# Finer-grained hand-offs between engines in the edge prologue, the node-degree counts and the token-routing stage

A Trainium2 kernel in raw Bass, reviewed for correctness before it was run.

## The reference

~~~python
import numpy as np
import jax
import jax.numpy as jnp
def _softmax(x, axis=-1):
    return jax.nn.softmax(x, axis=axis)
def _gelu(x):
    return jax.nn.gelu(x, approximate=True)
def _silu(x):
    return jax.nn.silu(x)
def _sigmoid(x):
    return jax.nn.sigmoid(x)
def _layernorm(x, axis=-1, eps=1e-05):
    m = jnp.mean(x, axis=axis, keepdims=True)
    v = jnp.var(x, axis=axis, keepdims=True)
    return (x - m) / jnp.sqrt(v + eps)
def _scatter_add(tgt, idx, src, axis=0):
    return tgt.at[idx].add(src)
def _segment_sum(src, seg, n):
    return jax.ops.segment_sum(src, seg, n)
kernel_name = 'mk_gnn_ffn_d1_gnn_r8_1ee2d4'
def setup_inputs(seed: int=0):
    np.random.seed(seed)
    _w = jnp.asarray
    def _rec_inputs():
        import jax
        import jax.numpy as jnp
        _gk = jax.random.key(seed)
        x = -0.0002117 + 1 * jax.random.normal(jax.random.fold_in(_gk, 1), (1250, 512), jnp.float32)
        _s = jax.random.randint(jax.random.fold_in(_gk, 2), (20000,), 0, 1250, jnp.int32)
        _d = jax.random.randint(jax.random.fold_in(_gk, 3), (20000,), 0, 1250, jnp.int32)
        _loop = jnp.arange(1250, dtype=jnp.int32)
        src = jnp.concatenate([_s, _d, _loop])
        dst = jnp.concatenate([_d, _s, _loop])
        _o = jnp.argsort(dst, stable=True)
        src = src[_o]
        dst = dst[_o]
        return (x, src, dst)
    x, src, dst = _rec_inputs()
    def _L0_gnn_setup():
        import jax, jax.numpy as jnp
        import numpy as np
        N = 6250
        IN_CH = 512
        OUT_CH = 512
        DEG = 32
        E = N * DEG
        key = jax.random.key(seed)
        kx, kwc, kwn, kb, ke = jax.random.split(key, 5)
        x = jax.random.normal(kx, (N, IN_CH), dtype=jnp.float32)
        bound = 1.0 / np.sqrt(IN_CH)
        wc = jax.random.uniform(kwc, (IN_CH, OUT_CH), minval=-bound, maxval=bound, dtype=jnp.float32)
        wn = jax.random.uniform(kwn, (IN_CH, OUT_CH), minval=-bound, maxval=bound, dtype=jnp.float32)
        bias = jax.random.uniform(kb, (OUT_CH,), minval=-bound, maxval=bound, dtype=jnp.float32)
        src = jnp.repeat(jnp.arange(N, dtype=jnp.int64), DEG)
        dst = jax.random.randint(ke, (E,), 0, N, dtype=jnp.int64)
        edge_index = jnp.stack([src, dst], axis=0)
        return {'x': x, 'wc': wc, 'wn': wn, 'bias': bias, 'edge_index': edge_index}
    _L0_gnn_all = _L0_gnn_setup()
    _L0_gnn_in = {k: v for k, v in _L0_gnn_all.items() if k in ('wc', 'wn', 'bias')}
    del _L0_gnn_all
    def _L0_ffn_setup():
        import jax, jax.numpy as jnp
        import numpy as np
        B, S, H, E, F = (4, 256, 512, 8, 512)
        key = jax.random.key(seed)
        k = jax.random.split(key, 7)
        x = jax.random.normal(k[0], (B, S, H), dtype=jnp.float32)
        Wr = jax.random.normal(k[1], (H, E), dtype=jnp.float32) / np.sqrt(H)
        br = jnp.zeros((E,), dtype=jnp.float32)
        W1 = jax.random.normal(k[2], (E, H, F), dtype=jnp.float32) / np.sqrt(H)
        b1 = jnp.zeros((E, F), dtype=jnp.float32)
        W2 = jax.random.normal(k[3], (E, F, H), dtype=jnp.float32) / np.sqrt(F)
        b2 = jnp.zeros((E, H), dtype=jnp.float32)
        return {'x': x, 'Wr': Wr, 'br': br, 'W1': W1, 'b1': b1, 'W2': W2, 'b2': b2}
    _L0_ffn_all = _L0_ffn_setup()
    _L0_ffn_in = {k: v for k, v in _L0_ffn_all.items() if k in ('Wr', 'br', 'W1', 'b1', 'W2', 'b2')}
    del _L0_ffn_all
    return {'x': x, 'src': src, 'dst': dst, 'L0_gnn_wc': _L0_gnn_in['wc'], 'L0_gnn_wn': _L0_gnn_in['wn'], 'L0_gnn_bias': _L0_gnn_in['bias'], 'L0_ffn_Wr': _L0_ffn_in['Wr'], 'L0_ffn_br': _L0_ffn_in['br'], 'L0_ffn_W1': _L0_ffn_in['W1'], 'L0_ffn_b1': _L0_ffn_in['b1'], 'L0_ffn_W2': _L0_ffn_in['W2'], 'L0_ffn_b2': _L0_ffn_in['b2']}
def reference(x, src, dst, L0_gnn_wc, L0_gnn_wn, L0_gnn_bias, L0_ffn_Wr, L0_ffn_br, L0_ffn_W1, L0_ffn_b1, L0_ffn_W2, L0_ffn_b2):
    import jax
    import jax.numpy as jnp
    def _L0_gnn_ref(x, wc, wn, bias, edge_index):
        import jax, jax.numpy as jnp
        import numpy as np
        N = 6250
        IN_CH = 512
        OUT_CH = 512
        DEG = 32
        E = N * DEG
        alpha = x @ wc
        beta = x @ wn
        src, dst = (edge_index[0], edge_index[1])
        sums = jax.ops.segment_sum(beta[dst], src, num_segments=x.shape[0])
        counts = jax.ops.segment_sum(jnp.ones_like(src, dtype=beta.dtype), src, num_segments=x.shape[0])
        gamma = sums / counts[:, None]
        return alpha + gamma + bias
    def _L0_ffn_ref(x, Wr, br, W1, b1, W2, b2):
        import jax, jax.numpy as jnp
        import numpy as np
        B, S, H, E, F = (4, 256, 512, 8, 512)
        b, s, h = x.shape
        xt = x.reshape(-1, h)
        logits = xt @ Wr + br
        probs = jax.nn.softmax(logits, axis=-1)
        G = jnp.max(probs, axis=-1)
        idx = jnp.argmax(probs, axis=-1)
        h1 = jax.nn.relu(jnp.einsum('nh,ehf->nef', xt, W1) + b1)
        eo = jnp.einsum('nef,efh->neh', h1, W2) + b2
        Eout = jnp.take_along_axis(eo, idx[:, None, None], axis=1)[:, 0, :]
        y = G[:, None] * Eout
        return y.reshape(b, s, h)
    edge_index = jnp.stack([src, dst])
    x = x + _L0_gnn_ref(_layernorm(x, axis=-1), L0_gnn_wc, L0_gnn_wn, L0_gnn_bias, edge_index)
    x = x + _L0_ffn_ref(_layernorm(x, axis=-1)[None], L0_ffn_Wr, L0_ffn_br, L0_ffn_W1, L0_ffn_b1, L0_ffn_W2, L0_ffn_b2)[0]
    return x
_drawn_inputs = setup_inputs
def setup_inputs(seed=0):
    import zlib
    import numpy as np
    out = dict(_drawn_inputs(seed))
    spreads = {'L0_ffn_br': (0.0, 0.1), 'L0_ffn_b1': (0.0, 0.348), 'L0_ffn_b2': (0.0, 0.1)}
    factors = {}
    for name, (base, spread) in spreads.items():
        noise = np.random.default_rng([zlib.crc32(name.encode()), seed]).standard_normal(out[name].shape)
        drawn = base * np.exp(spread * noise) if base else spread * noise
        out[name] = jnp.asarray(drawn.astype(out[name].dtype))
    for name, factor in factors.items():
        out[name] = (out[name] * factor).astype(out[name].dtype)
    return out
~~~

## The kernel before

This version passed the check below.

Parts that the change does not touch are left out, as marked.

~~~python
import numpy as np
import concourse.bass as bass
from concourse import mybir
from contextlib import ExitStack
P = 128
H = 512
KC = H // P
N = 1250
E_EDGES = 41250
NEXP = 8
NT = -(-N // P)
LAST = N - (NT - 1) * P
NS = NT * P
ET = -(-E_EDGES // P)
TPC = 33
ETP = NT * TPC
GRP = 3
NG = TPC // GRP
SB = NT
MARGIN = 12
WIN = 28
WC = WIN * SB
QN = 32
QB = P // QN
QC = QN * SB
ROW = H + 2
TOKT = (N - NEXP) // P + NEXP
SLOTS = TOKT * P
PAD_SRC, PAD_DST = 16384, 8192
N_PAD_EDGES = ETP * P - E_EDGES
EPS = 1e-5
HB = NT // 2
TURN = 4
ROUNDS = -(-SB // TURN)
NPAY = 6
AHEAD = 4
ADJ_EXACT = 2048
ACT_TILES = [r for r in range(TPC) if (r + 1) * 16 // TPC > r * 16 // TPC]
ACT_TILES_0 = [r for r in range(TPC) if r % 5]
BASE = [P * r // TPC - MARGIN for r in range(TPC)]
def segments(r):
    out, d = [], BASE[r]
# ... lines 43 to 48 left out
OPEN = {}
CLOSE = {}
# ... lines 51 to 54 left out
T_ID = 0
T_TRI = T_ID + P
T_IOTA = T_TRI + P
T_BASE = T_IOTA + WC
T_PAD = T_BASE + ETP
T_PAY = T_PAD + NT
T_PLACE = T_PAY + NT * NPAY
T_KMOD = T_PLACE + NT * NEXP
T_DIFF = T_KMOD + 1
T_TRI8 = T_DIFF + P
T_COLS = T_TRI8 + NEXP * NEXP
T_WIDE = HB * P
# ... lines 67 to 96 left out
def build(nc, x, src, dst, wc, wn, bias, Wr, br, W1, b1, W2, b2, tab, out):
    f32, bf16, f16, i32 = mybir.dt.float32, mybir.dt.bfloat16, mybir.dt.float16, mybir.dt.int32
    f32r = mybir.dt.float32r
    ALU, ACT, AX = mybir.AluOpType, mybir.ActivationFunctionType, mybir.AxisListType.X
    beta_rows = nc.dram_tensor("beta_rows", (NS, H), f32, kind="Internal").ap()
    node_rows = nc.dram_tensor("node_rows", (NS, ROW), f32, kind="Internal").ap()
    ctx = ExitStack()
    with ctx:
        def sb(name, shape, dt):
            return ctx.enter_context(nc.sbuf_tensor(name, shape, dt))
        def pb(name, shape, dt=f32):
            return ctx.enter_context(nc.psum_tensor(name, shape, dt))
        def sem(name):
            return ctx.enter_context(nc.semaphore(name))
        OH = P + WC
        with nc.sbuf_tensor("beta", [P, 2, NT, H], f32r) as beta:
            with nc.sbuf_tensor("ring", [P, TPC, OH], bf16) as ring:
                with nc.sbuf_tensor("lists", [P, 4 * ETP + H], f32) as lists:
# ... lines 115 to 119 left out
        with nc.sbuf_tensor("adj", [P, NT, NS], f16) as adj:
            with nc.sbuf_tensor("w_graph", [P, 2, KC, H], f32) as w_graph:
                pass
            with nc.sbuf_tensor("lhs", [P, 2, NT, P], f32r) as lhs:
# ... lines 124 to 135 left out
        X = xrow[:, :].rearrange("p (i c) -> p i c", i=NT)
# ... lines 137 to 223 left out
        gate_s = sb("gate_s", [P, TOKT], f32)
        bankA = [pb(f"bankA{q}", [P, H]) for q in range(QB)]
        bankT = pb("bankT", [P, H])
        bankB = pb("bankB", [P, H])
        bankC = pb("bankC", [P, H])
        bankR = pb("bankR", [P, H])
        names = """edges_loaded tables_loaded small_loaded wn_loaded wc_loaded w1_loaded w2_loaded
            pad_rows_zero edge_pads_set iota_ready consts_ready edges_float edges_turned edges_turned_out
            stats_ready var_ready std_ready rstd_ready xn_ready bias_added xT_turned xT_ready beta_done beta_hi beta_rest
            lhs_ready alpha_done alpha_added hot_ready tiles_done bank_out turned turned_out
            sums_checked checks_summed flag_ready dve_pre dve_in act_pre
            took took_slow sums_done x1_ready x1_kept dve_fast dve_slow var2_ready std2_ready xn2_ready xn2_turned xT2_ready logits_done
            shift_ready exp_ready chosen ranked dve_route slots_ready experts_ready b1_ready pick_ready
            b1_turned b2_parts b2_stacked stairs_ready rows_kept rows_stored later_rows sent_ready at_slots nodes_ready diff_ready
            xs_ready xs_turned xs_out h_done h_out h_turned hT_ready y_done y_ready row_ready y_stored
            beta_whole beta_stored wide_loaded slow_lists col_ready got_rows wide_ready edge_summed slow_x1
            act_relu pool_pre b1col_ready dve_ffn""".split()
        S = {n: sem(n) for n in names}
        x_loaded = [sem(f"x_loaded{i}") for i in range(NT)]
# ... lines 243 to 246 left out
        w2v = w2_sb[:, :].rearrange("p (e k n) -> p e k n", e=NEXP, k=KC)
        block = ctx.enter_context(nc.Block())
        @block.sync
        def _(sp):
            sp.dma_start(X[:, 0, 0:H], x[0:P, :]).then_inc(x_loaded[0], 16)
            sp.wait_ge(s("edge_pads_set"), 1)
            for a, ids in enumerate((src, dst)):
                for c in range(2):
                    sp.dma_start(raw[:, a, c * P:(c + 1) * P],
                                 ids[c * P * P:(c + 1) * P * P].rearrange("(t e) -> t e", e=P)).then_inc(s("edges_loaded"), 16)
                full = (E_EDGES - 2 * P * P) // P
                at = (2 * P + full) * P
                sp.dma_start(raw[0:full, a, 2 * P:3 * P],
                             ids[2 * P * P:at].rearrange("(t e) -> t e", e=P)).then_inc(s("edges_loaded"), 16)
                sp.dma_start(raw[full:full + 1, a, 2 * P:2 * P + E_EDGES - at],
                             ids[at:E_EDGES].rearrange("(t e) -> t e", t=1)).then_inc(s("edges_loaded"), 16)
            sp.dma_start(wn_sb, wn.rearrange("(k p) n -> p k n", p=P)).then_inc(s("wn_loaded"), 16)
            sp.dma_start(wc_sb, wc.rearrange("(k p) n -> p k n", p=P)).then_inc(s("wc_loaded"), 16)
            for i in range(1, NT):
                n = P if i < NT - 1 else LAST
                if i == NT - 1:
                    sp.wait_ge(s("pad_rows_zero"), 1)
                sp.dma_start(X[0:n, i, 0:H], x[i * P:i * P + n, :]).then_inc(x_loaded[i], 16)
            sp.wait_ge(s("iota_ready"), 3)
            for e in range(W1_LATE, NEXP):
                sp.dma_start(w1v[:, e], W1[e].rearrange("(k p) n -> p k n", p=P)).then_inc(s("w1_loaded"), 16)
            sp.wait_ge(s("tiles_done"), NT * NG)
            sp.wait_ge(s("b2_parts"), 3)
            def after_ring():
                for e in range(W1_LATE):
                    sp.dma_start(w1v[:, e], W1[e].rearrange("(k p) n -> p k n", p=P)).then_inc(s("w1_loaded"), 16)
                for e in range(W2_LATE, NEXP):
                    sp.dma_start(w2v[:, e], W2[e].rearrange("(k p) n -> p k n", p=P)).then_inc(s("w2_loaded"), 16)
            sp.wait_ge(s("flag_ready"), 1)
            slow = sp.value_load(flag_i[0:1, 0:1], min_val=0, max_val=1 << 30)
            def store_rows():
                with sp.Fori(0, NT) as i:
                    sp.wait_ge(s("x1_kept"), i + 1)
                    sp.wait_ge(s("rows_kept"), i + 1)
                    sp.dma_start(node_rows[bass.ds(i * P, P), :],
# ... lines 287 to 305 left out
        def _(pool):
# ... lines 307 to 319 left out
            def take_wait(took, col):
                pool.tensor_tensor(taker[:, col:col + 1], eps[:, :], eps[:, :], ALU.add).then_inc(took, 1)
            last_node, last_beta = pool.to_reg(N - 1), pool.to_reg(NS - 1)
            pool.wait_ge(s("small_loaded"), 80)
            with pool.Fori(0, NT) as i:
                pool.wait_ge(s("xn_ready"), i + 1)
                pool.tensor_tensor(X[:, bass.ds(i, 1), 0:H].squeeze(1), X[:, bass.ds(i, 1), 0:H].squeeze(1),
                                   bias_b[:, :], ALU.add).then_inc(s("bias_added"), 1)
            pool.wait_ge(s("b2_parts"), 3)
            pool.wait_ge(s("consts_ready"), 1)
            for a in range(3):
                pool.dma_start(b2_stack[a * NEXP:(a + 1) * NEXP, :], b2_part[:, a, :]).then_inc(s("b2_stacked"), 16)
# ... lines 332 to 335 left out
            with pool.Else():
                pool.wait_ge(s("beta_stored"), 16 * NT)
                pool.wait_ge(s("slow_lists"), 2)
                def gather(t, h):
                    wait_for(pool, s("edge_summed"), t + h * ETP)
                    pool.tensor_copy(gather_col[:, :], gather_at[:, bass.ds(t, 1)]).then_inc(s("col_ready"), 1)
                    wait_for(pool, s("took_slow"), t + h * ETP)
                    pool.wait_ge(s("col_ready"), t + (h * ETP + 1))
                    take_wait(s("took_slow"), 2)
                    pool.indirect_dma_start(got_row, None, beta_rows,
                                            bass.IndirectOffsetOnAxis(ap=gather_col[:, :], axis=0),
                                            bounds_check=last_beta, oob_is_err=False).then_inc(s("got_rows"), 16)
                for h in range(2):
                    gather(0, h)
                    with pool.Fori(1, ETP) as t:
                        gather(t, h)
            pool.nop()
            pool.wait_ge(s("rows_stored"), 16 * NT)
            pool.wait_ge(s("nodes_ready"), 1)
            for j in range(TOKT):
                pool.indirect_dma_start(rows[:, j, :], None, node_rows,
                                        bass.IndirectOffsetOnAxis(ap=node_i[:, j:j + 1], axis=0),
                                        bounds_check=last_beta, oob_is_err=False
                                        ).then_inc(rows_got[j] if j < AHEAD else s("later_rows"), 16)
            def store_result(j):
                wait_for(pool, s("took"), j)
                pool.wait_ge(s("y_ready"), j + 1)
                take_wait(s("took"), 1)
                pool.indirect_dma_start(out, bass.IndirectOffsetOnAxis(ap=row_at[:, :], axis=0), y_out, None,
                                        bounds_check=last_node, oob_is_err=False).then_inc(s("y_stored"), 16)
            store_result(0)
            with pool.Fori(1, TOKT) as j:
                store_result(j)
        @block.scalar
        def _(act):
# ... lines 371 to 374 left out
            def turned_evac(c, k):
                n = min(TURN, SB - k * TURN) * P
                act.wait_ge(s("turned"), c * ROUNDS + (k + 1))
                nc.scalar.copy(adj[:, bass.ds(c, 1), k * TURN * P:k * TURN * P + n].squeeze(1),
                               bankR[:, 0:n]).then_inc(s("turned_out"), 1)
            def widen(i, par, d0=0, d1=NT):
                nc.scalar.copy(lhs[:, par, d0:d1, :], adj[:, d0:d1, bass.ds(i * P, P)]).then_inc(s("lhs_ready"), 1)
            def stairs(i, g, first):
                if not first:
# ... lines 384 to 392 left out
            def xT_copy(i):
                act.wait_ge(s("xT_turned"), i + 1)
                nc.scalar.copy(xT[:, :], bankT[:, :]).then_inc(s("xT_ready"), 1)
            act.wait_ge(s("consts_ready"), 1)
            root(0)
            def body(i, first=False, final=False):
                def bank(q):
                    act.wait_ge(s("tiles_done"), i * NG + (CLOSE[(0, q)] // GRP + 1))
                    bank_evac(i, q)
                if first:
                    xT_copy(0)
                    act.wait_ge(s("iota_ready"), 2)
                    for g in range(4):
                        stairs(i, g, first)
                    root(1)
                else:
                    if not final:
                        root(i + 1)
# ... lines 411 to 418 left out
                act.wait_ge(s("beta_done"), i + 1)
                nc.scalar.copy(beta[:, 0, bass.ds(i, 1), :].squeeze(1), bankB[:, :]).then_inc(s("beta_hi"), 1)
                if first:
                    stairs(i, 4, first)
# ... lines 423 to 499 left out
        def _(dve):
            V = nc.vector
            ch = Chain(dve, s("dve_pre"))
            V.memset(X[96:P, NT - 1, 0:H], 0.0).then_inc(s("pad_rows_zero"), 1)
            dve.wait_ge(x_loaded[0], 16)
            V.bn_stats(stats[:, :], X[:, 0, 0:H]).then_inc(s("stats_ready"), 1)
            dve.wait_ge(s("stats_ready"), 1)
            V.bn_aggr(mv[:, :], stats[:, :]).then_inc(s("var_ready"), 1)
            dve.wait_ge(s("tables_loaded"), 16)
            V.tensor_copy(iota16[:, :], tabs[:, T_IOTA:T_IOTA + WC])
            V.tensor_copy(trib[:, :], tabs[:, T_TRI:T_TRI + P])
            V.tensor_copy(pay[:, :, :], tabs[:, T_PAY:T_PAY + NT * NPAY].rearrange("p (i v) -> p i v", i=NT))
            V.tensor_copy(diff[:, :], tabs[:, T_DIFF:T_DIFF + P]).then_inc(s("iota_ready"), 1)
            dve.wait_ge(s("std_ready"), 1)
            V.reciprocal(rstd[:, :], std[:, :]).then_inc(s("rstd_ready"), 1)
            dve.wait_ge(s("rstd_ready"), 1)
            V.tensor_scalar(xn[:, :], X[:, 0, 0:H], mv[:, 0:1], rstd[:, :], ALU.subtract,
                            ALU.mult).then_inc(s("xn_ready"), 1)
            dve.wait_ge(s("edges_loaded"), 16 * 8)
            V.tensor_copy(rawf, raw).then_inc(s("edges_float"), 1)
            dve.wait_ge(s("edges_turned"), 1)
            ch.link(V.tensor_copy(src_i, bankA[0][:, 0:ETP]))
            V.tensor_copy(dst_f, bankA[1][:, 0:ETP]).then_inc(s("edges_turned_out"), 1)
            V.tensor_scalar(lane, src_i, P - 1, None, ALU.bitwise_and)
            ch.link(V.tensor_scalar(block_i, src_i, 7, None, ALU.arith_shift_right))
            V.tensor_copy(lane_f, lane)
            V.tensor_scalar(lane_half[:, :], lane, 0.5, None, ALU.add)
            dve.wait_ge(s("edges_turned_out"), 1)
            ch.link(V.scalar_tensor_tensor(key, dst_f, float(SB), block_i, ALU.mult, ALU.add))
            V.tensor_tensor(key, key, tabs[:, T_BASE:T_BASE + ETP], ALU.subtract).then_inc(s("iota_ready"), 1)
            dve.wait_ge(s("iota_ready"), 2)
            def add_alpha(i):
                dve.wait_ge(s("alpha_done"), i + 1)
                dve.wait_ge(s("bias_added"), i + 1)
                V.tensor_tensor(X[:, bass.ds(i, 1), 0:H].squeeze(1), X[:, bass.ds(i, 1), 0:H].squeeze(1),
                                bankC[:, :], ALU.add).then_inc(s("alpha_added"), 1)
            def body(i, first=False, final=False):
                on_act = ACT_TILES_0 if first else ACT_TILES
                for g in range(NG):
                    if not first:
                        dve.wait_ge(s("tiles_done"), i * NG + (g + 1 - NG))
                    if g == 1 and not final:
                        dve.wait_ge(s("stats_ready"), i + 2)
# ... lines 543 to 550 left out
                    if g == 0:
                        if first:
                            dve.wait_ge(x_loaded[1], 16)
                        if not final:
                            V.bn_stats(stats[:, :], X[:, bass.ds(i + 1, 1), 0:H].squeeze(1)).then_inc(s("stats_ready"), 1)
# ... lines 556 to 561 left out
                        V.reciprocal(rstd[:, :], std[:, :]).then_inc(s("rstd_ready"), 1)
                    if g == 4 and not final:
                        dve.wait_ge(s("rstd_ready"), i + 2)
                        dve.wait_ge(s("xT_turned"), i + 1)
                        V.tensor_scalar(xn[:, :], X[:, bass.ds(i + 1, 1), 0:H].squeeze(1), mv[:, 0:1], rstd[:, :],
                                        ALU.subtract, ALU.mult).then_inc(s("xn_ready"), 1)
                    if g == 9:
                        dve.wait_ge(s("beta_hi"), i + 1)
                        V.tensor_tensor(beta[:, 1, bass.ds(i, 1), :].squeeze(1), bankB[:, :],
                                        beta[:, 0, bass.ds(i, 1), :].squeeze(1), ALU.subtract).then_inc(s("beta_rest"), 1)
            body(0, first=True)
            ch.link(V.tensor_scalar(missed, key, float(WC), None, ALU.is_ge))
            ch.link(V.scalar_tensor_tensor(missed, key, 0.0, missed, ALU.is_lt, ALU.add))
            for i in range(2, NT):
                dve.wait_ge(x_loaded[i], 16)
            V.tensor_reduce(checks[:, 0:1], missed, AX, ALU.add).then_inc(s("iota_ready"), 1)
            with dve.Fori(1, NT - 1) as i:
                body(i)
            body(NT - 1, final=True)
            add_alpha(NT - 1)
            dve.wait_ge(s("small_loaded"), 80)
            V.tensor_copy(b2_part[:, 0, :], b2_sb).then_inc(s("b2_parts"), 1)
            dve.wait_ge(s("b2_parts"), 1)
# ... lines 585 to 589 left out
            ch.link(V.tensor_reduce(count[:, :], bank_sums[:, :], AX, ALU.max))
            V.tensor_scalar(checks[:, 1:2], count[:, :], float(ADJ_EXACT), None, ALU.is_ge).then_inc(s("sums_checked"), 1)
            dve.wait_ge(s("checks_summed"), 1)
            ch.link(V.tensor_reduce(flag_f[:, :], bankB[:, 0:2], AX, ALU.add))
            V.tensor_scalar(flag_i[:, :], flag_f[:, :], float(N_PAD_EDGES), None, ALU.subtract).then_inc(s("flag_ready"), 1)
            dve.wait_ge(s("b1_turned"), 1)
            V.tensor_copy(b1T[:, :], bankC[:, 0:NEXP * KC]).then_inc(s("b1_ready"), 1)
            def second_norm(i, ch):
                ch.link(V.bn_stats(stat2[:, :], part[:, :]))
                V.tensor_copy(taker[:, 0:1], stat2[:, 0:1])
                V.bn_aggr(mv2[:, 0:2], stat2[:, :]).then_inc(s("var2_ready"), 1)
                dve.wait_ge(s("std2_ready"), i + 1)
                ch.link(V.reciprocal(mv2[:, 1:2], std2[:, :]))
                wait_for(dve, s("xn2_turned"), i)
                V.tensor_scalar(xn[:, :], part[:, :], mv2[:, 0:1], mv2[:, 1:2], ALU.subtract, ALU.mult).then_inc(s("xn2_ready"), 1)
                V.tensor_copy(X[:, bass.ds(i, 1), H:H + 2].squeeze(1), mv2[:, :]).then_inc(s("rows_kept"), 1)
            dve.wait_ge(s("flag_ready"), 1)
            slow = dve.value_load(flag_i[0:1, 0:1], min_val=0, max_val=1 << 30)
            with dve.If(slow == 0):
                def graph_out(i, par):
                    c = Chain(dve, s("dve_fast"), i * 4)
                    Xi = X[:, bass.ds(i, 1), 0:H].squeeze(1)
                    dve.wait_ge(s("sums_done"), i + 1)
                    c.link(V.tensor_tensor(count[:, :], bankA[2 + par][:, 0:1], padding[:, bass.ds(i, 1)], ALU.add))
                    c.link(V.reciprocal(rcount[:, :], count[:, :]))
                    wait_for(dve, s("x1_kept"), i)
                    V.scalar_tensor_tensor(part[:, :], bankA[par][:, :], rcount[:, 0:1], Xi, ALU.mult, ALU.add).then_inc(s("x1_ready"), 1)
                    dve.wait_ge(s("x1_ready"), i + 1)
                    second_norm(i, c)
                    assert c.n == 4
                graph_out(0, 0)
                graph_out(1, 1)
# ... lines 622 to 624 left out
            with dve.Else():
                dve.wait_ge(s("lhs_ready"), 3)
                def rejoin(i):
                    wait_for(dve, s("beta_stored"), i * 16)
                    V.tensor_tensor(whole_beta, beta[:, 0, bass.ds(i, 1), :].squeeze(1),
                                    beta[:, 1, bass.ds(i, 1), :].squeeze(1), ALU.add).then_inc(s("beta_whole"), 1)
                rejoin(0)
                with dve.Fori(1, NT) as i:
                    rejoin(i)
                V.tensor_scalar(gather_at, dst_f, float(NS - 1), None, ALU.min).then_inc(s("slow_lists"), 1)
                dve.wait_ge(s("wide_loaded"), 16)
                for h in range(2):
                    V.tensor_scalar(src_rel, src_i, float(h * T_WIDE), None, ALU.subtract).then_inc(s("slow_lists"), 1)
                    dve.wait_ge(s("slow_lists"), 2 + h)
                    def wide(t):
                        wait_for(dve, s("edge_summed"), t + h * ETP)
                        V.tensor_scalar(wide_hot, wide_iota, src_rel[:, bass.ds(t, 1)], None,
                                        ALU.is_equal).then_inc(s("wide_ready"), 1)
                    wide(0)
                    with dve.Fori(1, ETP) as t:
                        wide(t)
                    dve.wait_ge(s("edge_summed"), (h + 1) * ETP)
                    c = Chain(dve, s("dve_slow"), 2 * HB * h)
                    sums = [bankA[0], bankA[1], bankA[2], bankA[3], bankT]
# ... lines 649 to 674 left out
            ch.link(V.tensor_reduce(top[:, :], logit[:, :, :], AX, ALU.max))
            V.tensor_tensor(shifted[:, :, :], logit[:, :, :], over_exp(top[:, :]), ALU.subtract).then_inc(s("shift_ready"), 1)
            ch.link(V.tensor_tensor(eqmax[:, :, :], logit[:, :, :], over_exp(top[:, :]), ALU.is_equal))
            ch.link(V.scalar_tensor_tensor(place[:, :, :], eqmax[:, :, :], -float(NEXP - 1), not_top, ALU.mult, ALU.add))
            ch.link(V.tensor_reduce(best[:, :], place[:, :, :], AX, ALU.min))
            V.tensor_tensor(hot[:, :, :], over_tiles(iota8), over_exp(best[:, :]), ALU.is_equal).then_inc(s("chosen"), 1)
            dve.wait_ge(s("exp_ready"), 1)
            ch.link(V.tensor_reduce(esum[:, :], expo[:, :, :], AX, ALU.add))
            ch.link(V.reciprocal(gate[:, :], esum[:, :]))
            ch.link(V.tensor_copy(pay[:, :, 3], gate[:, :]))
            dve.wait_ge(s("ranked"), 1)
            ch.link(V.tensor_scalar(n_exp[:, :], bankC[:, P:P + NEXP], float(P - 1), None, ALU.add))
            ch.link(V.tensor_scalar(t_exp[:, :], n_exp[:, :], 7, None, ALU.arith_shift_right))
# ... lines 688 to 694 left out
            ch.link(V.scalar_tensor_tensor(slot_i[:, :], padding, float(2 * SLOTS), slot_f[:, :], ALU.mult, ALU.add))
            ch.link(V.tensor_tensor(gate_rest[:, :], gate[:, :], pay[:, :, 3], ALU.subtract))
            ch.link(V.tensor_copy(pay[:, :, 4], gate_rest[:, :]))
            ch.link(V.tensor_tensor(pay[:, :, 5], gate_rest[:, :], pay[:, :, 4], ALU.subtract))
            V.tensor_scalar(slot_lane[:, :], slot_i[:, :], P - 1, None, ALU.bitwise_and)
            ch.link(V.tensor_scalar(slot_tile[:, :], slot_i[:, :], 7, None, ALU.arith_shift_right))
            V.tensor_copy(slot_lane_f[:, :], slot_lane[:, :])
            ch.link(V.tensor_copy(slot_tile_f[:, :], slot_tile[:, :]))
            sh = [P, NT, TOKT]
            V.tensor_tensor(tile_hot[:, :, :], tabs[:, T_IOTA:T_IOTA + TOKT].unsqueeze(1).broadcast_to(sh),
                            slot_tile_f[:, :].unsqueeze(2).broadcast_to(sh), ALU.is_equal)
            for i in range(NT):
                last = V.tensor_scalar(lane_hot[:, i, :], iota16[:, 0:P], slot_lane_f[:, i:i + 1], None, ALU.is_equal)
            ch.link(last)
            sh = [P, NT, NPAY, TOKT]
            V.tensor_tensor(sent[:, :, :, :], tile_hot[:, :, :].unsqueeze(2).broadcast_to(sh),
                            pay[:, :, :].unsqueeze(3).broadcast_to(sh), ALU.mult).then_inc(s("sent_ready"), 1)
            dve.wait_ge(s("at_slots"), 1)
            ch.link(V.tensor_copy(got[:, :, :], bankC[:, 2 * P:2 * P + NPAY * TOKT].rearrange("p (v j) -> p v j", v=NPAY)))
            ch.link(V.scalar_tensor_tensor(node_f[:, :], got[:, 0, :], float(P), got[:, 1, :], ALU.mult, ALU.add))
            V.tensor_copy(node_i[:, :], node_f[:, :]).then_inc(s("nodes_ready"), 1)
            ch.link(V.scalar_tensor_tensor(out_f[:, :], got[:, 2, :], -float(SLOTS), node_f[:, :], ALU.mult, ALU.add))
            V.tensor_scalar(out_i[:, :], out_f[:, :], float(SLOTS), None, ALU.add)
            ch.link(V.tensor_tensor(gate_s[:, :], got[:, 3, :], got[:, 4, :], ALU.add))
            ch.link(V.tensor_tensor(gate_s[:, :], gate_s[:, :], got[:, 5, :], ALU.add))
            ft = [P, TOKT, NEXP]
            ch.link(V.tensor_tensor(tiles_to[:, :], first_slot[:, :], tiles_f[:, :], ALU.add))
            ch.link(V.tensor_tensor(past[:, :, :], tabs[:, T_IOTA:T_IOTA + TOKT].unsqueeze(2).broadcast_to(ft),
                                    tiles_to[:, :].unsqueeze(1).broadcast_to(ft), ALU.is_ge))
            ch.link(V.tensor_reduce(exp_f[:, :], past[:, :, :], AX, ALU.add))
            ch.link(V.tensor_scalar(exp_f[:, :], exp_f[:, :], float(NEXP - 1), None, ALU.min))
            V.tensor_copy(exp_i[:, :], exp_f[:, :]).then_inc(s("experts_ready"), 1)
            ch.link(V.tensor_tensor(exp_hot[:, :, :], iota8.unsqueeze(1).broadcast_to(ft),
                                    exp_f[:, :].unsqueeze(2).broadcast_to(ft), ALU.is_equal))
            dve.wait_ge(s("b1_ready"), 1)
            b1v = b1T[:, :].rearrange("p (e c) -> p c e", c=KC)
            assert TOKT * NEXP <= H
# ... lines 732 to 736 left out
            def xs_norm(j):
                wait_for(dve, s("xs_turned"), j)
                r = rows[:, bass.ds(j, 1), :].squeeze(1)
                V.tensor_scalar(xn[:, :], r[:, 0:H], r[:, H:H + 1], r[:, H + 1:H + 2], ALU.subtract,
                                ALU.mult).then_inc(s("xs_ready"), 1)
            def h_evac(j):
                dve.wait_ge(s("h_done"), j + 1)
# ... lines 744 to 746 left out
            def result(j):
# ... lines 748 to 751 left out
                V.scalar_tensor_tensor(y_out, bankA[0][:, :], gate_s[:, bass.ds(j, 1)], r[:, 0:H], ALU.mult,
                                       ALU.add).then_inc(s("y_ready"), 1)
            dve.wait_ge(rows_got[0], 16)
            xs_norm(0)
            V.tensor_scalar(pick[:, :, :], exp_f[:, :].unsqueeze(2).broadcast_to([P, TOKT, P]),
                            tabs[:, T_KMOD:T_KMOD + 1], None, ALU.is_equal).then_inc(s("pick_ready"), 1)
            dve.wait_ge(rows_got[1], 16)
            xs_norm(1)
# ... lines 760 to 771 left out
            result(TOKT - 2)
            result(TOKT - 1)
        @block.tensor
        def _(pe):
            mm = nc.tensor.matmul
            def turn_edges():
                pe.wait_ge(s("edges_float"), 1)
                for a in range(2):
                    for c in range(3):
                        last = nc.tensor.transpose(bankA[a][:, c * P:(c + 1) * P], rawf[:, a, c * P:(c + 1) * P], ident)
                last.then_inc(s("edges_turned"), 1)
            def turn(c, k):
                pe.wait_ge(s("bank_out"), (c + 1) * QB)
                wait_for(pe, s("turned_out"), c * ROUNDS + k)
                for b in range(k * TURN, min((k + 1) * TURN, SB)):
                    at = (b - k * TURN) * P
                    last = mm(bankR[:, at:at + P], chunk[:, b, :], diff[:, :], start=True, stop=True)
                last.then_inc(s("turned"), 1)
            def tiles(i, g, first, final):
                pe.wait_ge(s("hot_ready"), i * NG + (g + 1))
                pe.wait_ge(s("stairs_ready"), i * NG + (g + 1))
# ... lines 793 to 805 left out
            def body(i, first=False, final=False):
# ... lines 807 to 816 left out
                if first:
                    pe.wait_ge(s("wn_loaded"), 16)
                else:
                    pe.wait_ge(s("beta_rest"), i)
# ... lines 821 to 829 left out
                else:
                    pe.wait_ge(s("wc_loaded"), 16)
                for c in range(KC):
                    last = mm(bankC[:, :], xT[:, c * P:(c + 1) * P], wc_sb[:, c, :], start=c == 0, stop=c == KC - 1)
                last.then_inc(s("alpha_done"), 1)
                if not first:
                    turn(i - 1, 2)
                else:
                    pe.wait_ge(s("edges_turned_out"), 1)
                    for g in range(4):
                        tiles(i, g, first, final)
                for g in range(4, NG):
                    tiles(i, g, first, final)
            body(0, first=True)
            body(1)
# ... lines 845 to 847 left out
            pe.wait_ge(s("alpha_added"), NT)
            pe.wait_ge(s("small_loaded"), 80)
            nc.tensor.transpose(bankC[:, 0:NEXP * KC], b1_rows[:, :], ident[0:NEXP * KC, 0:NEXP * KC]).then_inc(s("b1_turned"), 1)
            def partial(d, par=0):
                for a in range(2):
                    last = mm(bankA[par][:, :], lhs[:, par, d, :], beta[:, a, d, :], start=d == 0 and a == 0,
# ... lines 854 to 864 left out
            pe.wait_ge(s("beta_rest"), NT)
            mm(bankB[:, 0:2], onesf[:, :], checks[:, :], start=True, stop=True).then_inc(s("checks_summed"), 1)
            partial(5)
            partial(6)
# ... lines 869 to 872 left out
            def second_turn(i):
                pe.wait_ge(s("xn2_ready"), i + 1)
                for c in range(KC):
                    last = nc.tensor.transpose(bankT[:, c * P:(c + 1) * P], xn[:, c * P:(c + 1) * P], ident)
                last.then_inc(s("xn2_turned"), 1)
            def router(i):
                pe.wait_ge(s("xT2_ready"), i + 1)
                for c in range(KC):
                    last = mm(bankB[:, bass.ds(i * NEXP, NEXP)], xT[:, c * P:(c + 1) * P], wr_sb[:, c, :],
                              start=c == 0, stop=c == KC - 1)
                last.then_inc(s("logits_done"), 1)
            pe.wait_ge(s("beta_rest"), NT)
            pe.wait_ge(s("flag_ready"), 1)
            slow = pe.value_load(flag_i[0:1, 0:1], min_val=0, max_val=1 << 30)
            with pe.If(slow == 0):
                def sums(i, par, first=False):
                    for d in range(NT):
                        mm(bankA[2 + par][:, 0:1], adj[:, d, bass.ds(i * P, P)], onesb[:, 0:1], start=d == 0, stop=d == NT - 1,
                           skip_group_check=True)
                    pe.wait_ge(s("lhs_ready"), i + 2)
                    for d in range(NT - 1 if first else 0, NT):
                        last = partial(d, par)
                        if d == HB and not first:
                            second_turn(i - 1)
                    last.then_inc(s("sums_done"), 1)
                    if not first:
                        router(i - 1)
                sums(0, 0, first=True)
                sums(1, 1)
                with pe.Fori(1, NT // 2) as m:
                    for par in range(2):
                        pe.wait_ge(s("x1_ready"), m * 2 + (par - 1))
                        sums(m * 2 + par, par)
                second_turn(NT - 1)
                router(NT - 1)
            with pe.Else():
                acc = [bankA[0], bankA[1], bankA[2], bankA[3], bankT]
                def edge(t, first=False):
                    pe.wait_ge(s("got_rows"), (t + 1) * 16)
                    pe.wait_ge(s("wide_ready"), t + 1)
# ... lines 913 to 928 left out
            pe.nop()
            pe.wait_ge(s("chosen"), 1)
            hv = hot[:, :, :].rearrange("p i e -> p (i e)")
            W = NT * NEXP
            mm(bankC[:, 0:W], trib[:, :], hv, start=True, stop=True, skip_group_check=True)
            for k in range(1, NT):
                mm(bankC[:, k * NEXP:W], onesb[:, :], hv[:, 0:W - k * NEXP], start=False, stop=True,
                   skip_group_check=True)
            for k in range(NT):
                last = mm(bankC[:, P:P + NEXP], onesb[:, :], hv[:, k * NEXP:(k + 1) * NEXP], start=False, stop=True,
                          skip_group_check=True)
            last.then_inc(s("ranked"), 1)
            pe.wait_ge(s("sent_ready"), 1)
            for i in range(NT):
                last = mm(bankC[:, 2 * P:2 * P + NPAY * TOKT], lane_hot[:, i, :],
                          sent[:, i, :, :].rearrange("p v j -> p (v j)"), start=i == 0, stop=i == NT - 1)
            last.then_inc(s("at_slots"), 1)
            def xs_turn(j):
                pe.wait_ge(s("xs_ready"), j + 1)
                for c in range(KC):
                    last = nc.tensor.transpose(bankT[:, c * P:(c + 1) * P], xn[:, c * P:(c + 1) * P], ident)
                last.then_inc(s("xs_turned"), 1)
            def expert_of(j):
# ... lines 952 to 968 left out
            def h_turn(j):
# ... lines 970 to 972 left out
                last.then_inc(s("h_turned"), 1)
            pe.wait_ge(s("experts_ready"), 1)
            xs_turn(0)
            pe.wait_ge(s("w1_loaded"), 16 * NEXP)
            up(0)
            xs_turn(1)
# ... lines 979 to 995 left out
_INS = ['x', 'src', 'dst', 'L0_gnn_wc', 'L0_gnn_wn', 'L0_gnn_bias', 'L0_ffn_Wr', 'L0_ffn_br', 'L0_ffn_W1', 'L0_ffn_b1',
        'L0_ffn_W2', 'L0_ffn_b2']
def kernel(**inputs):
# ... lines 999 to 1002 left out
    for name in _INS:
        a = np.ascontiguousarray(inputs[name])
        arrays[f"in_{name}"] = a
        args.append(nc.dram_tensor(f"in_{name}", a.shape, mybir.dt.from_np(a.dtype), kind="ExternalInput").ap())
    t = tables()
    arrays["tables"] = t
    args.append(nc.dram_tensor("tables", t.shape, mybir.dt.float32, kind="ExternalInput").ap())
    args.append(nc.dram_tensor("result", (N, H), mybir.dt.float32, kind="ExternalOutput").ap())
# ... lines 1011 to 1014 left out
~~~

## The change

The change shortens several serial stretches by splitting coarse hand-offs. Source and destination edge lists get their own load, float, transpose and evacuation steps, with ScalarE evacuating the destination list. The window check moves into the second tile's loop body, and the degree counts signal VectorE before the neighbour sums finish. In routing, GpSimd builds three of the ten lane one-hots, and the payload scatter becomes two matmul groups in two PSUM banks, so the node indices, and the row gathers that need them, are ready earlier.

~~~diff
--- before.py
+++ after.py
@@ -32,8 +32,9 @@
 HB = NT // 2
 TURN = 4
 ROUNDS = -(-SB // TURN)
 NPAY = 6
+POOL_HOTS = 3
 AHEAD = 4
 ADJ_EXACT = 2048
 ACT_TILES = [r for r in range(TPC) if (r + 1) * 16 // TPC > r * 16 // TPC]
 ACT_TILES_0 = [r for r in range(TPC) if r % 5]
@@ -226,15 +227,15 @@
         bankT = pb("bankT", [P, H])
         bankB = pb("bankB", [P, H])
         bankC = pb("bankC", [P, H])
         bankR = pb("bankR", [P, H])
-        names = """edges_loaded tables_loaded small_loaded wn_loaded wc_loaded w1_loaded w2_loaded
-            pad_rows_zero edge_pads_set iota_ready consts_ready edges_float edges_turned edges_turned_out
+        names = """src_loaded dst_loaded tables_loaded small_loaded wn_loaded wc_loaded w1_loaded w2_loaded
+            pad_rows_zero edge_pads_set iota_ready consts_ready edges_float edges_turned src_out dst_out
             stats_ready var_ready std_ready rstd_ready xn_ready bias_added xT_turned xT_ready beta_done beta_hi beta_rest
             lhs_ready alpha_done alpha_added hot_ready tiles_done bank_out turned turned_out
             sums_checked checks_summed flag_ready dve_pre dve_in act_pre
-            took took_slow sums_done x1_ready x1_kept dve_fast dve_slow var2_ready std2_ready xn2_ready xn2_turned xT2_ready logits_done
-            shift_ready exp_ready chosen ranked dve_route slots_ready experts_ready b1_ready pick_ready
+            took took_slow counts_done sums_done x1_ready x1_kept dve_fast dve_slow var2_ready std2_ready xn2_ready xn2_turned xT2_ready logits_done
+            shift_ready exp_ready chosen ranked dve_route slots_ready lanes_ready experts_ready b1_ready pick_ready
             b1_turned b2_parts b2_stacked stairs_ready rows_kept rows_stored later_rows sent_ready at_slots nodes_ready diff_ready
             xs_ready xs_turned xs_out h_done h_out h_turned hT_ready y_done y_ready row_ready y_stored
             beta_whole beta_stored wide_loaded slow_lists col_ready got_rows wide_ready edge_summed slow_x1
             act_relu pool_pre b1col_ready dve_ffn""".split()
@@ -249,21 +250,22 @@
         @block.sync
         def _(sp):
             sp.dma_start(X[:, 0, 0:H], x[0:P, :]).then_inc(x_loaded[0], 16)
             sp.wait_ge(s("edge_pads_set"), 1)
-            for a, ids in enumerate((src, dst)):
+            for a, (ids, loaded) in enumerate(((src, "src_loaded"), (dst, "dst_loaded"))):
                 for c in range(2):
                     sp.dma_start(raw[:, a, c * P:(c + 1) * P],
-                                 ids[c * P * P:(c + 1) * P * P].rearrange("(t e) -> t e", e=P)).then_inc(s("edges_loaded"), 16)
+                                 ids[c * P * P:(c + 1) * P * P].rearrange("(t e) -> t e", e=P)).then_inc(s(loaded), 16)
                 full = (E_EDGES - 2 * P * P) // P
                 at = (2 * P + full) * P
                 sp.dma_start(raw[0:full, a, 2 * P:3 * P],
-                             ids[2 * P * P:at].rearrange("(t e) -> t e", e=P)).then_inc(s("edges_loaded"), 16)
+                             ids[2 * P * P:at].rearrange("(t e) -> t e", e=P)).then_inc(s(loaded), 16)
                 sp.dma_start(raw[full:full + 1, a, 2 * P:2 * P + E_EDGES - at],
-                             ids[at:E_EDGES].rearrange("(t e) -> t e", t=1)).then_inc(s("edges_loaded"), 16)
+                             ids[at:E_EDGES].rearrange("(t e) -> t e", t=1)).then_inc(s(loaded), 16)
             sp.dma_start(wn_sb, wn.rearrange("(k p) n -> p k n", p=P)).then_inc(s("wn_loaded"), 16)
+            sp.dma_start(X[:, 1, 0:H], x[P:2 * P, :]).then_inc(x_loaded[1], 16)
             sp.dma_start(wc_sb, wc.rearrange("(k p) n -> p k n", p=P)).then_inc(s("wc_loaded"), 16)
-            for i in range(1, NT):
+            for i in range(2, NT):
                 n = P if i < NT - 1 else LAST
                 if i == NT - 1:
                     sp.wait_ge(s("pad_rows_zero"), 1)
                 sp.dma_start(X[0:n, i, 0:H], x[i * P:i * P + n, :]).then_inc(x_loaded[i], 16)
@@ -349,8 +351,12 @@
                     gather(0, h)
                     with pool.Fori(1, ETP) as t:
                         gather(t, h)
             pool.nop()
+            pool.wait_ge(s("slots_ready"), 1)
+            for i in range(POOL_HOTS):
+                last = pool.tensor_scalar(lane_hot[:, i, :], iota16[:, 0:P], slot_lane_f[:, i:i + 1], None, ALU.is_equal)
+            last.then_inc(s("lanes_ready"), 1)
             pool.wait_ge(s("rows_stored"), 16 * NT)
             pool.wait_ge(s("nodes_ready"), 1)
             for j in range(TOKT):
                 pool.indirect_dma_start(rows[:, j, :], None, node_rows,
@@ -400,8 +406,10 @@
                     act.wait_ge(s("tiles_done"), i * NG + (CLOSE[(0, q)] // GRP + 1))
                     bank_evac(i, q)
                 if first:
                     xT_copy(0)
+                    act.wait_ge(s("edges_turned"), 2)
+                    nc.scalar.copy(dst_f, bankA[1][:, 0:ETP]).then_inc(s("dst_out"), 1)
                     act.wait_ge(s("iota_ready"), 2)
                     for g in range(4):
                         stairs(i, g, first)
                     root(1)
@@ -514,27 +522,28 @@
             V.reciprocal(rstd[:, :], std[:, :]).then_inc(s("rstd_ready"), 1)
             dve.wait_ge(s("rstd_ready"), 1)
             V.tensor_scalar(xn[:, :], X[:, 0, 0:H], mv[:, 0:1], rstd[:, :], ALU.subtract,
                             ALU.mult).then_inc(s("xn_ready"), 1)
-            dve.wait_ge(s("edges_loaded"), 16 * 8)
-            V.tensor_copy(rawf, raw).then_inc(s("edges_float"), 1)
+            for a, loaded in enumerate(("src_loaded", "dst_loaded")):
+                dve.wait_ge(s(loaded), 16 * 4)
+                V.tensor_copy(rawf[:, a, :], raw[:, a, :]).then_inc(s("edges_float"), 1)
             dve.wait_ge(s("edges_turned"), 1)
-            ch.link(V.tensor_copy(src_i, bankA[0][:, 0:ETP]))
-            V.tensor_copy(dst_f, bankA[1][:, 0:ETP]).then_inc(s("edges_turned_out"), 1)
+            V.tensor_copy(src_i, bankA[0][:, 0:ETP]).then_inc(s("src_out"), 1)
+            dve.wait_ge(s("src_out"), 1)
             V.tensor_scalar(lane, src_i, P - 1, None, ALU.bitwise_and)
             ch.link(V.tensor_scalar(block_i, src_i, 7, None, ALU.arith_shift_right))
             V.tensor_copy(lane_f, lane)
             V.tensor_scalar(lane_half[:, :], lane, 0.5, None, ALU.add)
-            dve.wait_ge(s("edges_turned_out"), 1)
+            dve.wait_ge(s("dst_out"), 1)
             ch.link(V.scalar_tensor_tensor(key, dst_f, float(SB), block_i, ALU.mult, ALU.add))
             V.tensor_tensor(key, key, tabs[:, T_BASE:T_BASE + ETP], ALU.subtract).then_inc(s("iota_ready"), 1)
             dve.wait_ge(s("iota_ready"), 2)
             def add_alpha(i):
                 dve.wait_ge(s("alpha_done"), i + 1)
                 dve.wait_ge(s("bias_added"), i + 1)
                 V.tensor_tensor(X[:, bass.ds(i, 1), 0:H].squeeze(1), X[:, bass.ds(i, 1), 0:H].squeeze(1),
                                 bankC[:, :], ALU.add).then_inc(s("alpha_added"), 1)
-            def body(i, first=False, final=False):
+            def body(i, first=False, second=False, final=False):
                 on_act = ACT_TILES_0 if first else ACT_TILES
                 for g in range(NG):
                     if not first:
                         dve.wait_ge(s("tiles_done"), i * NG + (g + 1 - NG))
@@ -564,19 +573,22 @@
                         dve.wait_ge(s("rstd_ready"), i + 2)
                         dve.wait_ge(s("xT_turned"), i + 1)
                         V.tensor_scalar(xn[:, :], X[:, bass.ds(i + 1, 1), 0:H].squeeze(1), mv[:, 0:1], rstd[:, :],
                                         ALU.subtract, ALU.mult).then_inc(s("xn_ready"), 1)
+                    if g == 7 and second:
+                        ch.link(V.tensor_scalar(missed, key, float(WC), None, ALU.is_ge))
+                        ch.link(V.scalar_tensor_tensor(missed, key, 0.0, missed, ALU.is_lt, ALU.add))
+                        V.tensor_reduce(checks[:, 0:1], missed, AX, ALU.add).then_inc(s("iota_ready"), 1)
                     if g == 9:
                         dve.wait_ge(s("beta_hi"), i + 1)
                         V.tensor_tensor(beta[:, 1, bass.ds(i, 1), :].squeeze(1), bankB[:, :],
                                         beta[:, 0, bass.ds(i, 1), :].squeeze(1), ALU.subtract).then_inc(s("beta_rest"), 1)
             body(0, first=True)
-            ch.link(V.tensor_scalar(missed, key, float(WC), None, ALU.is_ge))
-            ch.link(V.scalar_tensor_tensor(missed, key, 0.0, missed, ALU.is_lt, ALU.add))
-            for i in range(2, NT):
+            dve.wait_ge(x_loaded[2], 16)
+            body(1, second=True)
+            for i in range(3, NT):
                 dve.wait_ge(x_loaded[i], 16)
-            V.tensor_reduce(checks[:, 0:1], missed, AX, ALU.add).then_inc(s("iota_ready"), 1)
-            with dve.Fori(1, NT - 1) as i:
+            with dve.Fori(2, NT - 1) as i:
                 body(i)
             body(NT - 1, final=True)
             add_alpha(NT - 1)
             dve.wait_ge(s("small_loaded"), 80)
@@ -608,11 +620,12 @@
             with dve.If(slow == 0):
                 def graph_out(i, par):
                     c = Chain(dve, s("dve_fast"), i * 4)
                     Xi = X[:, bass.ds(i, 1), 0:H].squeeze(1)
-                    dve.wait_ge(s("sums_done"), i + 1)
+                    dve.wait_ge(s("counts_done"), i + 1)
                     c.link(V.tensor_tensor(count[:, :], bankA[2 + par][:, 0:1], padding[:, bass.ds(i, 1)], ALU.add))
                     c.link(V.reciprocal(rcount[:, :], count[:, :]))
+                    dve.wait_ge(s("sums_done"), i + 1)
                     wait_for(dve, s("x1_kept"), i)
                     V.scalar_tensor_tensor(part[:, :], bankA[par][:, :], rcount[:, 0:1], Xi, ALU.mult, ALU.add).then_inc(s("x1_ready"), 1)
                     dve.wait_ge(s("x1_ready"), i + 1)
                     second_norm(i, c)
@@ -697,23 +710,26 @@
             ch.link(V.tensor_copy(pay[:, :, 4], gate_rest[:, :]))
             ch.link(V.tensor_tensor(pay[:, :, 5], gate_rest[:, :], pay[:, :, 4], ALU.subtract))
             V.tensor_scalar(slot_lane[:, :], slot_i[:, :], P - 1, None, ALU.bitwise_and)
             ch.link(V.tensor_scalar(slot_tile[:, :], slot_i[:, :], 7, None, ALU.arith_shift_right))
-            V.tensor_copy(slot_lane_f[:, :], slot_lane[:, :])
+            V.tensor_copy(slot_lane_f[:, :], slot_lane[:, :]).then_inc(s("slots_ready"), 1)
             ch.link(V.tensor_copy(slot_tile_f[:, :], slot_tile[:, :]))
             sh = [P, NT, TOKT]
             V.tensor_tensor(tile_hot[:, :, :], tabs[:, T_IOTA:T_IOTA + TOKT].unsqueeze(1).broadcast_to(sh),
                             slot_tile_f[:, :].unsqueeze(2).broadcast_to(sh), ALU.is_equal)
-            for i in range(NT):
+            for i in range(POOL_HOTS, NT):
                 last = V.tensor_scalar(lane_hot[:, i, :], iota16[:, 0:P], slot_lane_f[:, i:i + 1], None, ALU.is_equal)
             ch.link(last)
-            sh = [P, NT, NPAY, TOKT]
-            V.tensor_tensor(sent[:, :, :, :], tile_hot[:, :, :].unsqueeze(2).broadcast_to(sh),
-                            pay[:, :, :].unsqueeze(3).broadcast_to(sh), ALU.mult).then_inc(s("sent_ready"), 1)
+            sh = [P, NT, NPAY // 2, TOKT]
+            for v in range(0, NPAY, NPAY // 2):
+                V.tensor_tensor(sent[:, :, v:v + NPAY // 2, :], tile_hot[:, :, :].unsqueeze(2).broadcast_to(sh),
+                                pay[:, :, v:v + NPAY // 2].unsqueeze(3).broadcast_to(sh), ALU.mult).then_inc(s("sent_ready"), 1)
             dve.wait_ge(s("at_slots"), 1)
-            ch.link(V.tensor_copy(got[:, :, :], bankC[:, 2 * P:2 * P + NPAY * TOKT].rearrange("p (v j) -> p v j", v=NPAY)))
+            ch.link(V.tensor_copy(got[:, 0:3, :], bankC[:, 2 * P:2 * P + 3 * TOKT].rearrange("p (v j) -> p v j", v=3)))
             ch.link(V.scalar_tensor_tensor(node_f[:, :], got[:, 0, :], float(P), got[:, 1, :], ALU.mult, ALU.add))
             V.tensor_copy(node_i[:, :], node_f[:, :]).then_inc(s("nodes_ready"), 1)
+            dve.wait_ge(s("at_slots"), 2)
+            ch.link(V.tensor_copy(got[:, 3:6, :], bankR[:, 0:3 * TOKT].rearrange("p (v j) -> p v j", v=3)))
             ch.link(V.scalar_tensor_tensor(out_f[:, :], got[:, 2, :], -float(SLOTS), node_f[:, :], ALU.mult, ALU.add))
             V.tensor_scalar(out_i[:, :], out_f[:, :], float(SLOTS), None, ALU.add)
             ch.link(V.tensor_tensor(gate_s[:, :], got[:, 3, :], got[:, 4, :], ALU.add))
             ch.link(V.tensor_tensor(gate_s[:, :], gate_s[:, :], got[:, 5, :], ALU.add))
@@ -774,13 +790,13 @@
         @block.tensor
         def _(pe):
             mm = nc.tensor.matmul
             def turn_edges():
-                pe.wait_ge(s("edges_float"), 1)
                 for a in range(2):
+                    pe.wait_ge(s("edges_float"), a + 1)
                     for c in range(3):
                         last = nc.tensor.transpose(bankA[a][:, c * P:(c + 1) * P], rawf[:, a, c * P:(c + 1) * P], ident)
-                last.then_inc(s("edges_turned"), 1)
+                    last.then_inc(s("edges_turned"), 1)
             def turn(c, k):
                 pe.wait_ge(s("bank_out"), (c + 1) * QB)
                 wait_for(pe, s("turned_out"), c * ROUNDS + k)
                 for b in range(k * TURN, min((k + 1) * TURN, SB)):
@@ -834,9 +850,10 @@
                 last.then_inc(s("alpha_done"), 1)
                 if not first:
                     turn(i - 1, 2)
                 else:
-                    pe.wait_ge(s("edges_turned_out"), 1)
+                    pe.wait_ge(s("src_out"), 1)
+                    pe.wait_ge(s("dst_out"), 1)
                     for g in range(4):
                         tiles(i, g, first, final)
                 for g in range(4, NG):
                     tiles(i, g, first, final)
@@ -886,10 +903,11 @@
             slow = pe.value_load(flag_i[0:1, 0:1], min_val=0, max_val=1 << 30)
             with pe.If(slow == 0):
                 def sums(i, par, first=False):
                     for d in range(NT):
-                        mm(bankA[2 + par][:, 0:1], adj[:, d, bass.ds(i * P, P)], onesb[:, 0:1], start=d == 0, stop=d == NT - 1,
-                           skip_group_check=True)
+                        last = mm(bankA[2 + par][:, 0:1], adj[:, d, bass.ds(i * P, P)], onesb[:, 0:1], start=d == 0,
+                                  stop=d == NT - 1, skip_group_check=True)
+                    last.then_inc(s("counts_done"), 1)
                     pe.wait_ge(s("lhs_ready"), i + 2)
                     for d in range(NT - 1 if first else 0, NT):
                         last = partial(d, par)
                         if d == HB and not first:
@@ -937,13 +955,15 @@
             for k in range(NT):
                 last = mm(bankC[:, P:P + NEXP], onesb[:, :], hv[:, k * NEXP:(k + 1) * NEXP], start=False, stop=True,
                           skip_group_check=True)
             last.then_inc(s("ranked"), 1)
-            pe.wait_ge(s("sent_ready"), 1)
-            for i in range(NT):
-                last = mm(bankC[:, 2 * P:2 * P + NPAY * TOKT], lane_hot[:, i, :],
-                          sent[:, i, :, :].rearrange("p v j -> p (v j)"), start=i == 0, stop=i == NT - 1)
-            last.then_inc(s("at_slots"), 1)
+            pe.wait_ge(s("lanes_ready"), 1)
+            for v, to in ((0, bankC[:, 2 * P:2 * P + 3 * TOKT]), (1, bankR[:, 0:3 * TOKT])):
+                pe.wait_ge(s("sent_ready"), v + 1)
+                for i in range(NT):
+                    last = mm(to, lane_hot[:, i, :], sent[:, i, 3 * v:3 * v + 3, :].rearrange("p v j -> p (v j)"),
+                              start=i == 0, stop=i == NT - 1)
+                last.then_inc(s("at_slots"), 1)
             def xs_turn(j):
                 pe.wait_ge(s("xs_ready"), j + 1)
                 for c in range(KC):
                     last = nc.tensor.transpose(bankT[:, c * P:(c + 1) * P], xn[:, c * P:(c + 1) * P], ident)
~~~

## The check

The check is the build for the chip, then a run in the instruction-level simulator with its race detector on. The run must end, and the outputs must be finite and agree with the reference within bounds. The ways it can end:

A. it passes
B. a data race: two accesses to the same memory (SBUF, PSUM or DRAM) that nothing orders, a PSUM bank conflict among them
C. a semaphore race: a wait that different increments can meet, or an increment or clear that is not ordered with a wait and can change what the wait sees
D. deadlock or hang: instructions wait on each other for ever, whether the build finds the cycle, the simulator stops, or the run times out
E. NaN or inf turns up in an output or on the way
F. wrong values: finite, but they differ from the reference by more than the check allows
G. a read of memory that was never written or still holds another tile's data, or an access out of bounds
H. the build refuses the kernel: no space, an operand or instruction that the hardware rules do not allow, or a check of the builder such as low-precision accumulation
I. the chip stops the program with an error

## The review, before the run

**Edge prologue.** Each list takes 2 + 1 + 1 = 4 DMAs, so `dve.wait_ge(s(loaded), 16 * 4)` needs all of them. VectorE raises `edges_float` to 1 and then 2, and PE waits for `a + 1`. PE raises `edges_turned` to 1 and 2. VectorE reads `bankA[0]` at 1 while PE fills `bankA[1]`, which is another bank. ScalarE reads `bankA[1]` at 2.
- The tiles that reuse these banks wait for both `src_out` and `dst_out`.
- There is no cycle. ScalarE reaches the `dst_f` copy after `xT_copy(0)`, and both `edges_float` increments precede VectorE's wait on `dst_out`.
- VectorE's own wait no longer covers PE's read of `rawf[:, 1]`. The path `edges_turned` 2, ScalarE, `dst_out`, `key`, `iota_ready` still covers it before SP overwrites anything under `iota_ready` 3.
- Only `src_i`, `lane`, `block_i`, `lane_f` and `lane_half` are now written possibly during that read. They would have to overlay `rawf[:, 1]` to race. Their declarations are not shown.

**Window check.** `key` is complete at `iota_ready` 2 and is still needed by the tiles. `missed` is computed once, in the unrolled `body(1, second=True)`, so the `ch.link` counts stay static. `iota_ready` still reaches 3. Nothing in that body depends on the W1 loads that SP issues afterwards.

**X loads.** `X[:, 1]` only moves earlier. `body(0)` waits for `x_loaded[1]`, `x_loaded[2]` is awaited before `body(1)`, and tiles 3 to 9 before the `Fori(2, NT - 1)`. Each body but the last reads tile i+1, so all are covered.

**Degree counts.** `counts_done` rises once per `sums`, and VectorE waits for `i + 1`. It then reads `bankA[2 + par]` while PE writes other banks, such as `bankA[par]`, `bankT`, `bankB` or the other count bank. The same count bank is rewritten at i+2, after `x1_ready` has reached i+1, which follows VectorE's count read. `sums_done` is still awaited before `bankA[par]` is read. The chain still has four links.

**Lane one-hots.** GpSimd waits for `slots_ready`, raised by the write of `slot_lane_f`. `iota16` is older work of the same engine. GpSimd writes slices 0 to 2 and VectorE slices 3 to 9, so they are disjoint. PE waits for `lanes_ready` and then `sent_ready`, so both producers are covered. All operands are in SBUF, which GpSimd can access. `slots_ready` was already declared, but no shown line incremented it. The old write of `slot_i`, its natural place, carries no increment of it.
- GpSimd now waits here before `rows_stored` and `nodes_ready`. `nodes_ready` comes later on VectorE anyway, so no cycle arises.

**Split payload.** TOKT = 17, so each half has 51 columns: `bankC[:, 256:307]` and `bankR[:, 0:51]`. `sent_ready` and `at_slots` each go 1, 2 from one in-order engine.
- PE reads `sent[:, i, 0:3, :]` while VectorE writes `sent[:, :, 3:6, :]`. The two interleave by tile but share no byte.
- VectorE reads `bankC` while PE writes `bankR`, two banks. The second group's `start` clears bits only in `bankR`; the Trainium skill's PSUM page limits that clear to the bank and quadrants written.
- ScalarE's last read of `bankR`, in `turned_evac`, precedes the `lhs_ready` values PE has already consumed.
- Later FFN use of any bank follows `experts_ready`, which VectorE raises after copying `got[:, 3:6, :]`.
- The order of the payload values is kept.

**Numerics.** The ScalarE copy is fp32 to fp32, and the edge ids are small integers. The one-hots are the same comparison on another engine.

**Least trust.** First, the hidden overlays of the list buffers against `rawf[:, 1]`. Second, the interleaved halves of `sent`, if the race detector were coarser than bytes. Neither has a shown line against it.

A 82%, B 8%, C 2%, D 2%, E 1%, F 2%, G 1%, H 2%, I 0%.

Forecast: A

## The result

The version passed the check.

## Why

The version passed, so the race detector reported nothing on the path the run took and the result was within bounds. No run with one of these lines removed is shown. The slips named below are read from the code and were not run.

**Split of the edge lists.** PE puts the two lists in different banks and waits per list with `pe.wait_ge(s("edges_float"), a + 1)`. VectorE takes `bankA[0]` at `edges_turned` 1, and ScalarE takes `bankA[1]` at 2. The tiles that reuse both banks wait for `src_out` and `dst_out`. A ScalarE wait of 1 would have let the `dst_f` copy meet PE's transposes in the same bank. PE's `dst_out` wait keeps the first tiles off `bankA[1]` directly. Their waits for `hot_ready` and `stairs_ready`, whose increments are left out above, may also imply it, since VectorE waits for `dst_out` before `key` and ScalarE waits for `iota_ready` 2 before its first `stairs`.

**Window check.** `iota_ready` has three increments: the `diff` copy, `key` and the `tensor_reduce` into `checks`. SP waits for 3 before the late `W1` loads. The flag `second` is set only in the unrolled `body(1, second=True)`. The same lines inside the `Fori(2, NT - 1)` body without that guard would have raised the semaphore on every trip, and the static count of `ch` would no longer have matched.

**X tiles.** Each body but the last reads tile i + 1. `body(1)` needs tile 2, and `dve.wait_ge(x_loaded[2], 16)` stands before it. The loop runs i = 2 to 8 and reads tiles 3 to 9, which `for i in range(3, NT)` awaits. Without the wait on tile 2, `bn_stats` would race the load.

**Degree counts.** `counts_done` rises after the last count matmul of each `sums` call. VectorE reads `bankA[2 + par]` while PE accumulates in `bankA[par]`. PE rewrites the same count bank two tiles later, after a wait for `x1_ready` of i + 1, and VectorE raises that after its count read. `sums_done` is still awaited before `bankA[par]` is read. Dropping that second wait would have read an unfinished sum in a bank that PE still writes.

**Routing.** TOKT is 1242 // 128 + 8 = 17, so a half payload is 51 columns. GpSimd writes `lane_hot` slices 0 to 2 and VectorE slices 3 to 9. PE waits for `lanes_ready` and then for `sent_ready` of v + 1. `ch.link(last)` finishes VectorE's slices and `tile_hot` before either half of `sent` is made.

The second matmul group goes to `bankR`. With both groups in `bankC`, VectorE's read of `bankC` for `got[:, 0:3, :]` could have met PE's writes in one bank. The copy of `got[:, 3:6, :]` waits for `at_slots` 2 and precedes `experts_ready`, so the FFN cannot overtake it. The row order of `got` is unchanged, and therefore so are `node_f`, `out_f` and `gate_s`.

**Not settled.** The flag `slow` selects one branch per run, and `counts_done` is used only where it is 0. Which branch the run took is not shown. The placement of `rawf` and of the list buffers is left out above. The pass says only that no race was reported between the early list writes and PE's read of `rawf[:, 1]`. No timing is shown, so whether the change saves time is open.

## On a chip

The pass gives no chip timing. On a chip the three GpSimd one-hots share an SBUF port pair with VectorE, and an overlapping VectorE instruction in a 2-port mode makes one of the two wait, which affects time and not values (the Trainium skill's SBUF page). `dst_f` must hold exact integers for the later comparisons, and no chip run above shows that the ScalarE copy is bit-exact there.

## The review in hindsight

The forecast was right. One step it rests on is the bank-by-bank account of the split payload: "VectorE reads `bankC` while PE writes `bankR`, two banks." The same reasoning for the counts traced the rewrite of the count bank at i+2 back to `x1_ready`.

Two steps were brief. "`iota16` is older work of the same engine" is right of VectorE, which writes it and raises `slots_ready`. GpSimd is the reader, so the order crosses engines and rests on `slots_ready`, raised after VectorE had already waited for `iota_ready` 2.

"ScalarE's last read of `bankR`, in `turned_evac`, precedes the `lhs_ready` values PE has already consumed" leans partly on calls in lines left out above. No race was reported at either place.

The two places of least trust, the placement of `rawf[:, 1]` and the interleaved halves of `sent`, raised no report.

## What to carry to other kernels

When one hand-off is split so that a consumer can start early, check what the producer still writes in that interval. In PSUM a later part that is written without a wait for the consumer's read needs another bank or quadrant, because engines conflict by bank and quadrant and not by address. When work moves to another engine, recheck each operand it reads for a semaphore path from that operand's writer. When work moves into a loop body, recount its increments over the trips.
